# A change to a kernel

A Trainium2 kernel in raw Bass. Each change is traced through the code before it is run; then its result is given, and at the end why.

## The inputs

From the reference program:

~~~python
kernel_name = 'mk_xattn_ffn_d1_seqx_r2_d04c1f'
~~~

The reference program's inputs, by name, type and shape:

~~~text
x: float32 [8, 512, 512]
ctx_1024: float32 [8, 77, 512]
mask_BxSxS2_bk1: bool [8, 512, 77]
L0_xattn_W_merge: float32 [512, 512]
L0_xattn_b_merge: float32 [512]
L0_ffn_sim_matrix: float32 [512, 16]
L0_ffn_gates: float32 [16]
L0_ffn_q_proj: float32 [16, 512, 64]
L0_ffn_k_proj: float32 [16, 512, 64]
L0_ffn_v_proj: float32 [16, 512, 64]
L0_ffn_o_proj: float32 [16, 64, 512]
~~~

## The kernel

This version passes the check below. Parts that the changes do not touch are left out, as marked.

~~~python
from contextlib import ExitStack
import concourse.bass as bass
from concourse import mybir
ALU = mybir.AluOpType
ACT = mybir.ActivationFunctionType
AX = mybir.AxisListType
F32 = mybir.dt.float32
F32R = mybir.dt.float32r
U8 = mybir.dt.uint8
U32 = mybir.dt.uint32
P = 128
NEG_INF = -1.0e9
CAUSAL_FILL = -1.0e30
LN_EPS = 1e-5
NORM_FLOOR = 1e-12
HEAD_SCALE = 0.125
# ... lines 17 to 44 left out
GATES_1_SLOT, GATES_3_SLOT = 0, 1
ADD_AT = {0: (), 1: (0, 1), 2: (2,), 3: (3,), 4: (4,), 5: (5,), 6: (6,), 7: (7,)}
SUM_SLOT, NORM_SLOT, H_T_SLOT = 2, 4, 6
# ... lines 48 to 54 left out
SCORE_4_SLOT, ATT_4_SLOT = 3, 4
# ... lines 56 to 59 left out
class Seq:
# ... lines 61 to 65 left out
    def now(self):
        return self.base + self.k
# ... lines 68 to 79 left out
def cross_attention_then_experts_kernel(nc, x, x_t, ctx_in, mask, merge_t, bias, sim, gates, w_qkv, w_o, out):
    B, S, D = x.shape
    C = ctx_in.shape[1]
    E = sim.shape[1]
    DH = w_qkv.shape[2] // E // 3
    TILES = S // P
    KC = D // P
    Q3 = 3 * DH
# ... lines 88 to 92 left out
    N_TILES = B * TILES
# ... lines 94 to 99 left out
    with whole:
        def sb(name, shape, dt=F32):
            return whole.enter_context(nc.sbuf_tensor(name, shape, dt))
        def ps(name):
            return whole.enter_context(nc.psum_tensor(name, [P, 512], F32))
        def sem(name):
            return whole.enter_context(nc.semaphore(name))
# ... lines 107 to 138 left out
        neg_half = sb("neg_half", [P, TILES])
        eps = sb("eps", [P, 1])
# ... lines 141 to 144 left out
        room = sb("room", [P, C])
        att = pair("att", [P, TILES, CP])
        merge = pair("merge", [P, D])
# ... lines 148 to 155 left out
        X2 = sb("X2", [P, D])
        H = sb("H", [P, D])
        hT = [(sb(f"hT{p}_hi", [P, D], F32R), hT_lo_over[p]) for p in range(2)]
        acc = [sb(f"acc{k}", [P, Q3]) for k in range(2)]
        nat = [sb(f"nat{p}", [P, 5 * DH]) for p in range(2)]
        kT_lo = sb("kT_lo", [P, S], F32R)
        probs = [sb(f"probs{p}", [P, S]) for p in range(2)]
# ... lines 163 to 168 left out
        resid = [sb(f"resid{p}", [P, D]) for p in range(2)]
        RW = sb("RW", [P, TILES, E])
        stats = sb("b_stats", [P, 6])
        mv = sb("b_mv", [P, 2])
        pow_tmp = sb("pow_tmp", [P, 2])
        pow_out = [sb(f"pow_out{p}", [P, 2]) for p in range(2)]
# ... lines 175 to 180 left out
        top = sb("top", [P, 8])
        top_at = sb("top_at", [P, 8], U32)
        spare = sb("spare", [P, 2])
        gate_bias = sb("gate_bias", [P, 1])
# ... lines 185 to 190 stand in the diff
        x_first = [X2[:], resid[0][:], resid[1][:], spare_wo[:, 6, :], spare_wo[:, 5, :]]
        xt_first = [XT[0][:], XT[1][:], probs[0][:], probs[1][:], spare_wo[:, 4, :]]
        x_next, xt_next = spare_wo[:, 7, :], probs[0][:]
        merge_first = ([mixedT[n // 2][:, n % 2 * 2:n % 2 * 2 + 2, :].rearrange("p c l -> p (c l)") for n in range(4)],
# ... lines 195 to 202 left out
        psQ = [ps(f"psQ{k}") for k in range(4)]
# ... lines 204 to 232 left out
        ctx_raw_in, ctx_dumped, centred = sem("ctx_raw_in"), sem("ctx_dumped"), sem("centred")
        merge_in, G_part, G_hi, G_lo = sem("merge_in"), sem("G_part"), sem("G_hi"), sem("G_lo")
        cs_in, cs_hi, cs_lo = sem("cs_in"), sem("cs_hi"), sem("cs_lo")
# ... lines 236 to 242 stand in the diff
        qkv_summed, expert_added = sem("qkv_summed"), sem("expert_added")
        nat_ready = sem("nat_ready")
        v_hi, v_lo = sem("v_hi"), sem("v_lo")
# ... lines 246 to 248 left out
        mix_hi, mix_lo, mix_used = sem("mix_hi"), sem("mix_lo"), sem("mix_used")
        st_gates = sem("st_gates")
        spread_in, last_in = sem("spread_in"), [sem(f"last_in{u}") for u in range(4)]
# ... lines 252 to 258 stand in the diff
        def bodies(eng, body, seqs):
            body(0, True, False)
            body(1, True, True)
            with eng.Fori(0, LOOP) as n:
# ... lines 263 to 270 left out
        def is_first(b):
            return isinstance(b, int) and b == 0
        def live(n, limit_n):
            return not isinstance(n, int) or n < limit_n
        def first_tile(b, j):
            return is_first(b) and j == 0
        def is_whole(t1):
            return isinstance(t1, int) and t1 < WHOLE
        def job_lists(k, b, qkv, lead):
            j, g = divmod(k, PAIRS)
            prepare = qkv and live(TILES * b + j + 1, N_TILES)
            cross = qkv and live(TILES * b + j + X1_LEAD, N_TILES)
            own = k >= LEAD
            return j, g, prepare, cross, (qkv if own else lead), (b if own else b - 1)
        def first_col(g):
            return E if g == 0 else 0
        def last_batch(ab):
            return isinstance(ab, int) and ab == B - 1
# ... lines 289 to 297 left out
        def bank_jobs(k, b, qkv, lead):
            j, g, prepare, cross, attn, ab = job_lists(k, b, qkv, lead)
            return (["probs"] * (attn and job(PROBS_T_AT, k, b) is not None)
                    + ["score"] * (is_first(b) and k == SCORE_4_SLOT)
                    + ["sum"] * (prepare and g == SUM_SLOT)
                    + ["score"] * (cross and g == X1_SCORE_SLOT and not first_tile(b, j))
                    + ["h"] * (prepare and g == H_T_SLOT)
                    + ["score"] * (first_tile(b, j) and g == H_T_SLOT)
                    + ["qk"] * (tile_copies(k, b, qkv, lead) is not None)
# ... lines 307 to 329 left out
        with nc.Block() as block:
            @block.sync
            def _(sp):
                moves = Seq()
                sp.dma_start(ctx_first[0], ctx_in[0]).then_inc(ld_ctx[0], 16)
                for n in range(TILES):
# ... lines 336 to 338 left out
                    if n == 1:
                        sp.dma_start(bias_f, bias).then_inc(ld_bias, 16)
                        sp.dma_start(sim_f, sim.rearrange("(c p) e -> p c e", p=P)).then_inc(ld_sim, 16)
                for n in range(TILES):
                    sp.dma_start(merge_raw[:, n, :], merge_t[:, n * D:(n + 1) * D]).then_inc(ld_merge[n], 16)
# ... lines 344 to 350 left out
                def keep_x2(t):
                    sp.wait_ge(stats_ready, t + 1)
                    sp.dma_start(row(x2_dram, t), X2[:]).then_inc(st_x2, 16)
                def load_x2(t):
                    sp.wait_ge(st_x2, 16 * t)
                    sp.wait_ge(h_ready, t)
                    sp.dma_start(X2[:], row(x, t)).then_inc(x2_in, 16)
                def load_x1(t1, q, h_moved):
                    sp.wait_ge(moved, h_moved)
                    sp.dma_start(H[:], row(x, t1)).then_inc(x1_in, 16)
# ... lines 361 to 368 left out
                def store_gates(b, h, gates_moved):
                    gate = gates_dram[bass.ds(b, 1), h].rearrange("a e l -> (a e) l")
                    sp.wait_ge(moved_lo, gates_moved)
# ... lines 372 to 419 left out
                def body(b, qkv, lead):
                    for k in range(SLOTS):
                        j, g, prepare, cross, attn, ab = job_lists(k, b, qkv, lead)
# ... lines 423 to 435 left out
                        if prepare and g == SUM_SLOT + 1:
# ... lines 437 to 442 left out
                        if prepare and g == NORM_SLOT + 1 and live(t + 2, N_TILES):
                            load_x2(t + 2)
                        if is_first(b) and qkv and k in WO_LOAD_AT:
# ... lines 446 to 448 left out
                        if is_first(b) and qkv and k == 9:
# ... lines 450 to 458 left out
                        if attn and job(STORE_Y_AT, k, b) is not None:
# ... lines 460 to 470 left out
            def _(pool):
# ... lines 472 to 475 left out
                pool.memset(neg_half[:], -0.5).then_inc(pool_init, 1)
                pool.memset(eps[:], LN_EPS).then_inc(pool_init, 1)
                pool.memset(half_e, -0.5).then_inc(pool_init, 1)
                pool.wait_ge(pool_init, 5)
                def limits(t1, q, p):
                    pool.drain()
                    pool.tensor_scalar(room[:], MASK[:, q, :], -1.0, -3.0e38, ALU.add, ALU.mult)
                    pool.drain()
                    pool.tensor_scalar(limit[p][:], room[:], NEG_INF, None, ALU.add).then_inc(limit_ready, 1)
                def x1_power(t1, p):
# ... lines 486 to 494 stand in the diff
                    pool.tensor_tensor(pow_out[p][:, 0:1], pow_tmp[:, 0:1], neg_half[:, 0:1], ALU.pow
                                       ).then_inc(pow_done, 1)
                    if padded:
                        pool.tensor_scalar(pow_tmp[:, 1:2], mv[:, 1:2], float(D), None, ALU.mult)
                    pool.drain()
                    for _ in range(2):
                        pool.tensor_tensor(pow_tmp[:, 1:2], pow_tmp[:, 1:2], pow_out[p][:, 0:1], ALU.mult)
                        pool.drain()
                    pool.tensor_scalar(pow_tmp[:, 1:2], pow_tmp[:, 1:2], NORM_FLOOR ** 2, None, ALU.max)
                    pool.drain()
                    pool.tensor_tensor(pow_out[p][:, 1:2], pow_tmp[:, 1:2], neg_half[:, 0:1], ALU.pow
                                       ).then_inc(norm_done, 1)
                pool.wait_ge(ld_mask, 16)
                for n in range(TILES):
                    if n >= 2:
                        pool.wait_ge(x1_max_ready, n - 1)
                    limits(n, n, n % 2)
                    x1_power(n, n % 2)
                    if n == 1:
                        pool.wait_ge(ld_sim, 16)
                        pool.tensor_tensor(sim_sq, sim_f, sim_f, ALU.mult)
                        for width in (2, 1):
                            pool.drain()
                            last = pool.tensor_tensor(sim_sq[:, 0:width, :], sim_sq[:, 0:width, :],
                                                      sim_sq[:, width:2 * width, :], ALU.add)
# ... lines 520 to 527 left out
                limits(TILES, TILES, 0)
                x1_power(TILES, 0)
                powers(0, 0, padded=True)
# ... lines 531 to 533 left out
                                   base=0, pattern=[[-1, P]], channel_multiplier=1).then_inc(pool_init, 1)
                def body(b, qkv, lead):
                    for k in range(SLOTS):
                        j, g, prepare, cross, attn, ab = job_lists(k, b, qkv, lead)
# ... lines 538 to 553 stand in the diff
                moves = Seq()
                def centre(src, dump, n):
                    act.activation(dump, src, ACT.Copy, scale=-1.0 / D, accum_out=ctx_mean[:, 0:1]).then_inc(ctx_dumped, 1)
                    act.wait_ge(ctx_dumped, n + 1)
                    act.activation(src, src, ACT.Identity, bias=ctx_mean[:, 0:1]).then_inc(centred, 1)
                def copy_whole_ctx():
                    for c in (0, 2):
                        act.wait_ge(moved, moves.step())
                        act.activation(ctx_f[0][:, c:c + 2, 0:C], ctx_bank(psT[moves.bank()]), ACT.Copy
                                       ).then_inc(moved_lo, 1)
                def copy_ctx(chunks=(0, 2), whole=None):
                    for c in chunks:
                        act.wait_ge(moved, moves.step())
                        if whole is not None:
                            act.activation(whole[:, c:c + 2, 0:C], ctx_bank(psT[moves.bank()]), ACT.Copy
                                           ).then_inc(whole_ctx, 1)
                        act.activation(ctxT[:, c:c + 2, 0, 0:C], ctx_bank(psT[moves.bank()]), ACT.Copy
                                       ).then_inc(moved_hi, 1)
                def copy_rows(p):
                    act.wait_ge(moved, moves.step())
                    act.activation(hT[p][0][:], psT[moves.bank()][:], ACT.Copy).then_inc(moved_hi, 1)
                def turned_high(t1, p):
                    act.wait_ge(xt_in, 16 * (t1 - X1_LEAD + 1))
                    act.activation(hT[p][0][:], XT[p][:], ACT.Copy).then_inc(xt_hi, 1)
                def x1_exp(t1, p):
                    act.wait_ge(x1_max_ready, t1 + 1)
                    act.activation(sc[p][:], sc[p][:], ACT.Exp, bias=x1_max[p][:, 0:1], accum_out=x1_sum[p][:]
                                   ).then_inc(x1_exp_done, 1)
                def x1_high(t1, q, p, batch):
                    act.wait_ge(x1_inv_ready, t1 + 1)
                    if q == 0 and not is_first(batch):
                        act.wait_ge(G_part, TILES * batch)
                    act.activation(att[0][:, q, 0:C], sc[p][:], ACT.Copy, scale=x1_inv[p][:, 0:1]).then_inc(att_hi, 1)
                def slice_high(t):
                    act.wait_ge(cs_in, 16 * (t + 1))
                    act.activation(cs[0][0:C, :], cs_raw[0:C, :], ACT.Copy).then_inc(cs_hi, 1)
                def w_high(g):
                    act.wait_ge(ld_w[g], 16)
                    act.activation(Wv[0][:, :, w_cols(g)], W_raw[:, :, w_cols(g)], ACT.Copy).then_inc(w_hi, 1)
                def merge_high(n):
                    act.wait_ge(ld_merge[n], 16)
                    act.activation(merge_first[0][n], merge_raw[:, n, :], ACT.Copy).then_inc(merge_hi, 1)
                def G_high(n):
                    act.wait_ge(G_part, TILES * (n + 1))
                    act.activation(G[0][0:C, :], psO[0:C, :], ACT.Copy).then_inc(G_hi, 1)
                def load_spread(b, h):
# ... lines 600 to 602 left out
                    if not is_first(b) or h:
# ... lines 604 to 615 left out
                act.activation(bias_hi, bias_f, ACT.Copy).then_inc(bias_made, 1)
# ... lines 617 to 633 left out
                act.activation(gate_e, gate_e, ACT.Exp, scale=-1.0).then_inc(gate_e_made, 1)
# ... lines 635 to 641 left out
                act.activation(simn[0], sim_f, ACT.Copy).then_inc(sim_hi, 1)
# ... lines 643 to 651 left out
                def body(b, qkv, lead):
                    for k in range(SLOTS):
                        j, g, prepare, cross, attn, ab = job_lists(k, b, qkv, lead)
                        t = TILES * b + j
                        t1, p1, q1 = t + X1_LEAD, (j + 1) % 2, (j + 1) % TILES
                        if qkv and is_first(b) and k == SCORE_4_SLOT:
                            moves.step()
                        if qkv and is_first(b) and k == PAIRS:
                            act.wait_ge(pool_init, 8)
                            act.activation(ident_r[:], ident[:], ACT.Copy).then_inc(const_ready, 1)
                            act.activation(causal_r[:], causal_f, ACT.Copy).then_inc(const_ready, 1)
                        if qkv and is_first(b) and k in WO_AT:
                            n = WO_AT[k]
                            act.wait_ge(ld_wo[2 * n // OC], 16)
                            act.activation(Wo[0][:, n, :], Wo_raw[:, n, :], ACT.Copy).then_inc(wo_hi, 1)
                        if qkv and k == SPREAD_SLOT:
                            load_spread(b, 0)
                        if attn and job(SCALE_AT, k, b) is not None:
                            i = job(SCALE_AT, k, b)
                            rows = probs[i % 2][:, 0:(i + 1) * P]
                            act.wait_ge(inv_made, TILES * ab + i + 1)
                            act.activation(rows, rows, ACT.Copy, scale=p_inv[i % 2][:, 0:1]).then_inc(probs_scaled, 1)
                        if attn and job(PROBS_T_AT, k, b) is not None:
                            i = job(PROBS_T_AT, k, b)
                            act.wait_ge(moved, moves.step())
                            if not is_first(ab) or i >= 2:
                                act.wait_ge(valued, 2 * ab + i // 2)
                            act.activation(keys_of(probsT[i // 2][0], i),
                                           psT[moves.bank()][:, 0:(i + 1) * P].rearrange("p (s l) -> p s l", l=P),
                                           ACT.Copy).then_inc(moved_hi, 1)
                        if cross and g == X1_HIGH_SLOT and not is_whole(t1):
# ... lines 683 to 694 stand in the diff
                            act.wait_ge(moved, moves.step())
                            if not isinstance(b, int) or bt >= 1:
                                act.wait_ge(scored, TILES * bt)
                                act.wait_ge(valued, 2 * bt)
                            src = psT[moves.bank()][:, 0:2 * P].rearrange("p (a s) -> p a s", a=2)
                            act.activation(qkT[:, :, i * P:(i + 1) * P], src, ACT.Copy).then_inc(moved_hi, 1)
                            act.activation(V[0][:, i, :, :], v_twice(i), ACT.Copy).then_inc(v_hi, 1)
                        if qkv and k in GATES_T_AT:
                            moves.step()
                        if qkv and k == CENTRE_AT and live(b + 2, B):
                            act.wait_ge(ctx_raw_in, 16 * (b + 1))
                            centre(ctx_raw[0:C, :], probs[0][0:C, :], b + 2)
# ... lines 707 to 710 left out
                        if attn and job(MIX_AT, k, b) is not None:
# ... lines 712 to 714 left out
                            if not isinstance(m, int) or m >= 2:
                                act.wait_ge(mix_used, m - 1)
                            act.activation(mixedT[0][:, 2 * (u % 2):2 * (u % 2) + 2, :], spread[:, 2 * u:2 * u + 2, :], ACT.Copy
                                           ).then_inc(mix_hi, 1)
                        if attn and job(SCORES_AT, k, b) is not None:
                            i = job(SCORES_AT, k, b)
                            act.wait_ge(neg_max_ready, TILES * ab + i + 1)
                            act.activation(probs[i % 2][:, 0:(i + 1) * P], score_bank(i, ab)[:, 0:(i + 1) * P], ACT.Exp,
                                           bias=neg_mx[i % 2][:, 1:2], scale=HEAD_SCALE,
                                           accum_out=p_sum[i % 2][:]).then_inc(exp_done, 1)
                        if attn and job(VALUES_AT, k, b) is not None:
                            h = job(VALUES_AT, k, b)
                            act.wait_ge(valued, 2 * ab + h + 1)
                            act.activation(attT[:], value_bank(h, ab)[:, 0:2 * P], ACT.Copy).then_inc(attT_out, 1)
                        if qkv and g == GATES_1_SLOT:
# ... lines 730 to 739 stand in the diff
                            x1_high(t1, q1, p1, b + (j + X1_LEAD) // TILES)
                        if qkv and g == SLICE_SLOT and live(t + 2, N_TILES):
                            slice_high(t + 2)
                bodies(act, body, [(moves, MOVES)])
            @block.vector
            def _(dve):
                own, moves, his = Seq(), Seq(), Seq()
                def link(ins):
                    ins.then_inc(own_done, 1)
                    dve.wait_ge(own_done, own.step())
                def lo(dst, cols, dst_hi, view=None):
                    moves.step()
                    bank = psT[moves.bank()]
                    src = bank[:, cols] if view is None else view(bank)
                    dve.wait_ge(moved_hi, his.step())
                    dve.tensor_tensor(dst, src, dst_hi.bitcast(F32), ALU.subtract).then_inc(moved_lo, 1)
                def low_rows(p):
                    lo(hT[p][1][:], slice(0, D), hT[p][0][:])
                def turned_low(t1, p):
                    dve.wait_ge(xt_hi, t1 - WHOLE + 1)
                    dve.tensor_tensor(hT[p][1][:], XT[p][:], hT[p][0][:].bitcast(F32), ALU.subtract).then_inc(xt_lo, 1)
# ... lines 761 to 763 left out
                def x1_moments(t1, p, tile):
                    dve.bn_stats(x1_stats[:], tile)
                    dve.drain()
                    dve.bn_aggr(x1_mv[:], x1_stats[:])
                    dve.drain()
                    if not isinstance(t1, int) or t1 >= 2:
                        dve.wait_ge(x1_scale_ready, t1 - 1)
                    dve.tensor_scalar(x1_var[p][:], x1_mv[:, 1:2], LN_EPS, float(D), ALU.add, ALU.mult
                                      ).then_inc(x1_var_ready, 1)
                def x1_limit(t1, p):
                    dve.wait_ge(moved, moves.step())
                    bank = psT[moves.bank()]
                    if is_whole(t1):
                        dve.wait_ge(x1_scale_ready, t1 + 1)
                        dve.wait_ge(limit_ready, t1 + 1)
                        dve.scalar_tensor_tensor(out=sc[p][:], in0=bank[:, 0:C], scalar=x1_scale[p][:, 0:1],
                                                 in1=limit[p][:], op0=ALU.mult, op1=ALU.min).then_inc(moved_lo, 1)
                    else:
                        dve.tensor_copy(sc[p][:], bank[:, CP:CP + C])
                        dve.drain()
                        dve.tensor_tensor(sc[p][:], bank[:, 0:C], sc[p][:], ALU.add).then_inc(moved_lo, 1)
                        dve.drain()
                        dve.wait_ge(x1_scale_ready, t1 + 1)
                        dve.wait_ge(limit_ready, t1 + 1)
                        dve.scalar_tensor_tensor(out=sc[p][:], in0=sc[p][:], scalar=x1_scale[p][:, 0:1],
                                                 in1=limit[p][:], op0=ALU.mult, op1=ALU.min)
                    dve.drain()
# ... lines 791 to 794 left out
                def x1_low(t1, q, p):
                    dve.wait_ge(att_hi, t1 + 1)
                    dve.scalar_tensor_tensor(out=att[1][:, q, 0:C], in0=sc[p][:], scalar=x1_inv[p][:, 0:1],
                                             in1=att[0][:, q, 0:C].bitcast(F32), op0=ALU.mult, op1=ALU.subtract
                                             ).then_inc(att_lo, 1)
                def slice_low(t):
                    dve.wait_ge(cs_hi, t + 1)
                    dve.tensor_tensor(cs[1][0:C, :], cs_raw[0:C, :], cs[0][0:C, :].bitcast(F32), ALU.subtract
                                      ).then_inc(cs_lo, 1)
                def w_low(g):
                    dve.wait_ge(w_hi, g + 1)
                    cols = w_cols(g)
                    dve.tensor_tensor(Wv[1][:, :, cols], W_raw[:, :, cols], Wv[0][:, :, cols].bitcast(F32),
                                      ALU.subtract).then_inc(w_lo, 1)
                def merge_low(n):
                    dve.wait_ge(merge_hi, n + 1)
                    dve.tensor_tensor(merge_first[1][n], merge_raw[:, n, :], merge_first[0][n].bitcast(F32), ALU.subtract
                                      ).then_inc(merge_lo, 1)
                def G_low(n):
                    dve.wait_ge(G_hi, n + 1)
                    dve.tensor_tensor(G[1][0:C, :], psO[0:C, :], G[0][0:C, :].bitcast(F32), ALU.subtract).then_inc(G_lo, 1)
                def add_x2(t):
                    n = moves.step()
                    dve.wait_ge(moved, n)
                    if t is not None:
                        dve.wait_ge(x2_in, 16 * t)
                    dve.tensor_tensor(X2[:], psT[moves.bank()][:], X2[:], ALU.add).then_inc(moved_lo, 1)
                    return n
                def row_stats(n, padded=False):
                    dve.wait_ge(moved_lo, n)
                    dve.bn_stats(stats[:], X2[:])
                    dve.drain()
                    last = dve.bn_aggr(mv[:], stats[:])
                    if padded:
# ... lines 829 to 838 stand in the diff
                                             in1=neg_sig[:], op0=ALU.mult, op1=ALU.add)
                    dve.drain()
                def gates_1(t):
                    link(dve.max(top[:], logit[:]))
                    dve.tensor_scalar(gate_bias[:], top[:, 0:1], -1.0, 0.0, ALU.mult, ALU.min).then_inc(gate_in_ready, 1)
                    dve.max_index(top_at[:], top[:], logit[:])
                    link(dve.tensor_scalar(none_open[:], top[:, 0:1], 0.0, -1.0, ALU.is_le, ALU.mult))
                    link(dve.tensor_scalar(spare[:], top_at[:, 0:2], -float(E), none_open[:, 0:1], ALU.add, ALU.mult))
                def gates_3(t, j):
                    dve.wait_ge(gate_exp_ready, t + 1)
                    link(dve.scalar_tensor_tensor(out=weight[:], in0=logit[:], scalar=0.0, in1=gate_exp[:],
                                                  op0=ALU.is_gt, op1=ALU.mult))
                    for n in range(2):
                        link(dve.scalar_tensor_tensor(out=weight[:], in0=rev[:], scalar=spare[:, n:n + 1], in1=weight[:],
                                                      op0=ALU.is_equal, op1=ALU.add))
                    link(dve.tensor_reduce(gate_sum[:], weight[:], AX.X, ALU.add))
                    link(dve.reciprocal(gate_inv[:], gate_sum[:]))
                    dve.tensor_scalar(RW[:, j, :], weight[:], gate_inv[:, 0:1], None, ALU.mult).then_inc(rw_ready, 1)
                def add_experts(b, j, g):
                    n = SLOTS * b + PAIRS * j + g
                    dve.wait_ge(qkv_summed, n + 1)
                    if g == 0:
                        dve.wait_ge(rw_ready, TILES * b + j + 1)
                    for e in range(2):
                        src = psQ[g % 4][:, first_col(g) + e * Q3:first_col(g) + (e + 1) * Q3]
                        w = RW[:, j, 2 * g + e:2 * g + e + 1]
# ... lines 865 to 873 stand in the diff
                dve.memset(cs[0][:].bitcast(F32), 1.0)
                dve.memset(cs[1][:].bitcast(F32), 0.0).then_inc(dve_init, 1)
                dve.wait_ge(pool_init, 5)
                dve.wait_ge(ld_x[0], 16)
# ... lines 878 to 883 left out
                dve.tensor_tensor(bias_lo, bias_f, bias_hi.bitcast(F32), ALU.subtract).then_inc(bias_made, 1)
# ... lines 885 to 908 left out
                link(dve.tensor_scalar(gate_e, gate_e, 1.0, None, ALU.add))
                link(dve.reciprocal(gate_e, gate_e))
                link(dve.tensor_scalar(neg_sig[:], gate_e, -1.0, None, ALU.mult))
                slice_low(0)
                G_low(0)
                dve.wait_ge(sim_rooted, 1)
                for c in range(KC):
                    last = dve.tensor_tensor(sim_f[:, c, :], sim_f[:, c, :], sim_rn, ALU.mult)
# ... lines 917 to 919 left out
                x2_moved = add_x2(None)
                row_stats(x2_moved, padded=True)
                dve.wait_ge(sim_hi, 1)
                dve.tensor_tensor(simn[1], sim_f, simn[0].bitcast(F32), ALU.subtract).then_inc(sim_lo, 1)
                low_ctx()
                normalise(0, 0)
                w_low(0)
# ... lines 927 to 933 stand in the diff
                        t = TILES * b + j
                        tp = j % 2
                        t1, p1, q1 = t + X1_LEAD, (j + 1) % 2, (j + 1) % TILES
                        if attn and job(INVERT_AT, k, b) is not None:
# ... lines 938 to 940 left out
                            if not isinstance(b, int) or a >= 2:
                                dve.wait_ge(probs_scaled, a - 1)
                            dve.reciprocal(p_inv[i % 2][:], p_sum[i % 2][:]).then_inc(inv_made, 1)
                        if qkv and g == GATES_1_SLOT:
                            dve.wait_ge(qkv_summed, SLOTS * b + k + 1)
                            read_logits(t, tp)
                            gates_1(t)
                        if qkv and g == GATES_3_SLOT:
# ... lines 949 to 963 stand in the diff
                            if g == ATT_4_SLOT + 1:
                                x1_low(TILES, 0, 0)
                            if g == ATT_4_SLOT + 2:
                                dve.wait_ge(x1_in, 32)
                                x1_moments(t1, p1, x_next)
                        if is_first(b) and qkv and k == PAIRS + 1:
                            x1_low(X1_LEAD, 1, 1)
                        if qkv and g == PAIRS - 1:
                            dve.wait_ge(expert_added, 2 * (SLOTS * b + k + 1))
                            qk_of = [a[:, 0:2 * DH].rearrange("p (a d) -> p a d", a=2).unsqueeze(2).broadcast_to(
                                [P, 2, 2, DH]) for a in acc]
                            dve.tensor_tensor(nat[tp][:, 0:4 * DH].rearrange("p (a r d) -> p a r d", a=2, r=2),
                                              qk_of[0], qk_of[1], ALU.add).then_inc(nat_ready, 1)
                            dve.tensor_tensor(nat[tp][:, 4 * DH:5 * DH], acc[0][:, 2 * DH:Q3], acc[1][:, 2 * DH:Q3],
                                              ALU.add).then_inc(nat_ready, 1)
                        if qkv and is_first(b) and k in WO_AT:
                            n = WO_AT[k]
                            dve.wait_ge(wo_hi, n + 1)
                            dve.tensor_tensor(Wo[1][:, n, :], Wo_raw[:, n, :], Wo[0][:, n, :].bitcast(F32),
                                              ALU.subtract).then_inc(wo_lo, 1)
                        if attn and job(Y_AT, k, b) is not None:
# ... lines 985 to 991 left out
                            dve.tensor_tensor(resid[i % 2][:], project_banks(i // 2, ab)[i % 2][:], resid[i % 2][:], ALU.add
                                              ).then_inc(y_ready, 1)
                        if attn and job(SCORES_AT, k, b) is not None:
# ... lines 995 to 998 left out
                            dve.tensor_scalar(neg_mx[i % 2][:, 1:2], neg_mx[i % 2][:, 0:1], HEAD_SCALE, None, ALU.mult
                                              ).then_inc(neg_max_ready, 1)
                        if attn and job(PROBS_T_AT, k, b) is not None:
                            i = job(PROBS_T_AT, k, b)
                            lo(keys_of(probsT[i // 2][1], i), None, keys_of(probsT[i // 2][0], i),
                               lambda bank: bank[:, 0:(i + 1) * P].rearrange("p (s l) -> p s l", l=P))
                        if cross and g == X1_HIGH_SLOT and not is_whole(t1):
# ... lines 1006 to 1011 stand in the diff
                            low_rows((j + 1) % 2)
                        n = tile_copies(k, b, qkv, lead)
                        if n is not None:
# ... lines 1015 to 1018 left out
                            dve.tensor_tensor(kT_lo[:, cols], psT[moves.bank()][:, P:2 * P],
                                              qkT[:, 1, cols].bitcast(F32), ALU.subtract)
                            dve.tensor_tensor(qkT[DH:P, 0, cols], psT[moves.bank()][DH:P, 0:P],
                                              qkT[DH:P, 0, cols].bitcast(F32), ALU.subtract).then_inc(moved_lo, 1)
                            dve.wait_ge(v_hi, TILES * bt + n + 1)
                            dve.tensor_tensor(V[1][:, n, :, :], v_twice(n), V[0][:, n, :, :].bitcast(F32),
                                              ALU.subtract).then_inc(v_lo, 1)
                        if qkv and k in GATES_T_AT:
                            n = 2 * b + GATES_T_AT[k]
                            dve.wait_ge(moved, moves.step())
                            if not is_first(b) or GATES_T_AT[k]:
                                dve.wait_ge(st_gates, 16 * n)
                            dve.tensor_copy(gatesT[:], psT[moves.bank()][0:E, 0:2 * P]).then_inc(moved_lo, 1)
# ... lines 1032 to 1035 left out
                        if attn and job(MIX_LO_AT, k, b) is not None:
                            h, u = job(MIX_LO_AT, k, b)
                            dve.wait_ge(mix_hi, 2 * TILES * ab + 4 * h + u + 1)
                            dve.tensor_tensor(mixedT[1][:, 2 * (u % 2):2 * (u % 2) + 2, :], spread[:, 2 * u:2 * u + 2, :],
                                              mixedT[0][:, 2 * (u % 2):2 * (u % 2) + 2, :].bitcast(F32), ALU.subtract
                                              ).then_inc(mix_lo, 1)
                        if attn and job(MIX_AT, k, b) is not None:
# ... lines 1043 to 1045 left out
                            else:
                                dve.wait_ge(spread_in, 32 * (2 * ab + h + 1))
                            dve.wait_ge(attT_out, 2 * ab + h + 1)
                            pair_of = spread[:, 2 * u:2 * u + 2, :]
# ... lines 1050 to 1063 stand in the diff
                            slice_low(t + 2)
                bodies(dve, body, [(own, OWN_STEPS), (moves, MOVES), (his, HIS)])
            @block.tensor
            def _(pe):
                moves, his = Seq(), Seq()
                def next_bank(ready, value, has_high=True):
# ... lines 1070 to 1072 left out
                    if not isinstance(n, int) or n >= 3:
                        pe.wait_ge(moved_lo, n - 2)
# ... lines 1075 to 1081 left out
                def move_ctx(tile, n, chunks=(0, 2)):
                    for c in chunks:
                        bank = ctx_bank(next_bank(centred, n + 1, has_high=not (isinstance(n, int) and n == 0)))
# ... lines 1085 to 1096 left out
                def x1_whole_score(n):
# ... lines 1098 to 1103 left out
                    if n == 0:
                        pe.wait_ge(moved_lo, 2)
# ... lines 1106 to 1122 left out
                def keep_busy(turns):
                    for _ in range(turns):
                        pe.transpose(psQ[3][:, 0:P], ident[:], ident[:])
# ... lines 1126 to 1143 left out
                move_rows(H, h_ready, 1)
                keep_busy(BUSY["rows"])
                since_h, since_qk = [0], [0]
                def body(b, qkv, lead):
                    qk_moved = {2: moves.now() - since_qk[0]}
                    probs_moved = {}
                    for k in range(SLOTS):
                        j, g, prepare, cross, attn, ab = job_lists(k, b, qkv, lead)
                        t = TILES * b + j
                        tp = j % 2
                        if qkv:
                            n = SLOTS * b + k
                            if k == 0:
                                pe.wait_ge(moved_lo, moves.now() - since_h[0])
                            elif g == 0:
                                pe.wait_ge(moved_lo, h_moved)
                            if is_first(b) and k == 0:
# ... lines 1161 to 1167 stand in the diff
                                    last = pe.matmul(psQ[g % 4][:, 0:first_col(g) + PW], a[:, c * P:(c + 1) * P],
                                                     w[:, c, E + g * PW - first_col(g):E + (g + 1) * PW],
                                                     start=(c == 0 and m == 0), stop=(c == KC - 1 and m == 2))
                            last.then_inc(qkv_summed, 1)
                        if attn and job(PROBS_T_AT, k, b) is not None:
                            i = job(PROBS_T_AT, k, b)
                            bank = next_bank(probs_scaled, TILES * ab + i + 1)
                            for s in range(i + 1):
                                last = pe.transpose(bank[:, s * P:(s + 1) * P], probs[i % 2][:, s * P:(s + 1) * P],
                                                    ident[:])
                            last.then_inc(moved, 1)
                            probs_moved[i] = moves.now()
                        if qkv and is_first(b) and k == SCORE_4_SLOT:
                            x1_whole_score(TILES)
                        if prepare and g == SUM_SLOT:
                            sum_x2(t + 1, b + (j + 1) // TILES)
                        if cross and g == X1_SCORE_SLOT and not first_tile(b, j):
                            x1_score(t + X1_LEAD, (j + 1) % 2)
                        if prepare and g == H_T_SLOT:
                            move_rows(H, h_ready, t + 2)
                            h_moved, h_count = moves.now(), moves.k
                        if first_tile(b, j) and g == H_T_SLOT:
                            x1_whole_score(X1_LEAD)
                        i = tile_copies(k, b, qkv, lead)
                        if i is not None:
# ... lines 1193 to 1197 left out
                            qk_moved[i], qk_count = moves.now(), moves.k
                        if qkv and k in GATES_T_AT:
                            h = GATES_T_AT[k]
                            bank = next_bank(rw_ready, TILES * b + 2 * h + 2, has_high=False)
                            for s in range(2):
                                last = pe.transpose(bank[0:E, place(s)], RW[:, 2 * h + s, :], ident[:])
# ... lines 1204 to 1206 left out
                        if attn and job(SCORES_AT, k, b) is not None:
# ... lines 1208 to 1210 left out
                            elif last_batch(ab) and i == 3:
                                pass
                            elif i % 2 == 1:
                                pe.wait_ge(exp_done, TILES * ab + i)
                            elif i == 2 or not is_first(ab):
                                pe.wait_ge(y_ready, TILES * ab + i)
                            pe.wait_ge(moved_lo, qk_moved[i])
# ... lines 1218 to 1228 left out
                        if attn and job(VALUES_AT, k, b) is not None:
                            h = job(VALUES_AT, k, b)
                            pe.wait_ge(exp_done, TILES * ab + 2 * h + 2)
                            pe.wait_ge(moved_lo, probs_moved[2 * h + 1])
# ... lines 1233 to 1250 left out
                        if attn and job(PROJECT_AT, k, b) is not None:
                            h, u, parts = job(PROJECT_AT, k, b)
                            h2 = 2 * ab + h
                            if u == 0 and parts[0] == 0:
                                pe.wait_ge(wo_lo, OC)
                                pe.wait_ge(attT_out, h2 + 1)
                                if h == 0:
                                    pe.wait_ge(G_lo, min(ab + 2, B) if isinstance(ab, int) else ab + 2)
# ... lines 1259 to 1277 left out
def kernel(x, ctx_1024, mask_BxSxS2_bk1, L0_xattn_W_merge, L0_xattn_b_merge, L0_ffn_sim_matrix, L0_ffn_gates,
# ... lines 1279 to 1283 left out
    E, D, DH = L0_ffn_q_proj.shape
# ... lines 1285 to 1287 left out
    qkv = _np.stack([_np.asarray(w) for w in (L0_ffn_q_proj, L0_ffn_k_proj, L0_ffn_v_proj)], 2)
# ... lines 1289 to 1312 left out
~~~

## The check

Each version is built for the chip and then run in the instruction-level simulator with its race detector on. The run must end, and the outputs must be finite and agree with the reference within bounds. A version can fail by a data race, a semaphore race, a deadlock, NaN or inf, wrong values, a read of memory that it has not written, or a refusal by the build. The simulator fills memory that was never written with NaN and refuses most reads of bytes that still belong to an earlier tile.

## Change 1, to the kernel above

~~~diff
--- before.py
+++ after.py
@@ -185,6 +185,8 @@
         none_open = sb("none_open", [P, 1])
         gate_sum = sb("gate_sum", [P, 1])
         gate_inv = sb("gate_inv", [P, 1])
+        row_mean = sb("row_mean", [P, 1])
+        row_sum = sb("row_sum", [P, 1])
         ctx_first = [spare_wo[0:C, n, :] for n in range(2)]
         centre_dump = spare_wo[0:C, 2, :]
         bias_f, bias_lo, bias_hi = spare_wo[0:1, 3, :], merge[1][0:1, :], kT_lo[0:1, :]
@@ -236,7 +238,7 @@
         x2_in, st_x2 = sem("x2_in"), sem("st_x2")
         res_in = [sem(f"res_in{p}") for p in range(2)]
         y_out = [sem(f"y_out{p}") for p in range(2)]
-        stats_ready = sem("stats_ready")
+        stats_ready, mean_made = sem("stats_ready"), sem("mean_made")
         pow_done, norm_done = sem("pow_done"), sem("norm_done")
         h_ready = sem("h_ready")
         moved, moved_hi, moved_lo = sem("moved"), sem("moved_hi"), sem("moved_lo")
@@ -252,7 +254,7 @@
         mix_made = sem("mix_made")
         even_projected, y_ready = sem("even_projected"), sem("y_ready")
         gate_in_ready, gate_exp_ready, rw_ready = sem("gate_in_ready"), sem("gate_exp_ready"), sem("rw_ready")
-        own_done = sem("own_done")
+        own_done, pair_scaled = sem("own_done"), sem("pair_scaled")
         MOVES, HIS, OWN_STEPS = 24, 14, 4 * (3 + 5) + 4
         LOOP = B - 4
         PLACED = 32
@@ -486,9 +488,14 @@
                     pool.wait_ge(x1_var_ready, t1 + 1)
                     pool.tensor_tensor(x1_scale[p][:], x1_var[p][:], neg_half[:, 0:1], ALU.pow
                                        ).then_inc(x1_scale_ready, 1)
-                def powers(t, p, padded=False):
+                def powers(t, p, padded=False, squares=False):
                     pool.wait_ge(stats_ready, t + 1)
-                    if not padded:
+                    if squares:
+                        pool.drain()
+                        pool.tensor_scalar(pow_tmp[:, 0:1], row_sum[:], 1.0 / D, LN_EPS, ALU.mult, ALU.add)
+                        pool.tensor_scalar(pow_tmp[:, 1:2], row_sum[:], 1.0, None, ALU.mult)
+                        pool.drain()
+                    elif not padded:
                         pool.tensor_tensor(pow_tmp[:, 0:1], mv[:, 1:2], eps[:], ALU.add)
                         pool.tensor_scalar(pow_tmp[:, 1:2], mv[:, 1:2], float(D), None, ALU.mult)
                         pool.drain()
@@ -538,16 +545,13 @@
                         t = TILES * b + j
                         t1, p1 = t + X1_LEAD, (j + 1) % 2
                         if prepare and g == SUM_SLOT:
-                            powers(t + 1, (j + 1) % 2, padded=first_tile(b, j))
+                            powers(t + 1, (j + 1) % 2, squares=first_tile(b, j))
                         if cross and g == X1_MOMENTS_SLOT:
                             pool.wait_ge(x1_in, 32 * (t1 - X1_LEAD + 1))
                             pool.wait_ge(x1_max_ready, t1 - 1)
-                            if first_tile(b, j):
-                                limits(t1, (j + 1) % TILES, p1)
-                                x1_power(t1, p1)
-                            else:
-                                x1_power(t1, p1)
-                                limits(t1, (j + 1) % TILES, p1)
+                            pool.tensor_tensor(room[:, 0:1], neg_half[:, 0:1], eps[:], ALU.add)
+                            limits(t1, (j + 1) % TILES, p1)
+                            x1_power(t1, p1)
                 bodies(pool, body, [])
             @block.scalar
             def _(act):
@@ -683,12 +687,20 @@
                             turned_high(t1, p1)
                         if prepare and g == SUM_SLOT:
                             moves.step()
+                        if first_tile(b, j) and g == SUM_SLOT:
+                            act.wait_ge(moved_lo, moves.now())
+                            act.activation(probs[1][:], X2[:], ACT.Copy, scale=-1.0 / D, accum_out=row_mean[:]
+                                           ).then_inc(mean_made, 1)
+                            act.wait_ge(mean_made, 1)
+                            act.activation(probs[1][:], X2[:], ACT.Square, bias=row_mean[:, 0:1], accum_out=row_sum[:]
+                                           ).then_inc(stats_ready, 1)
                         if cross and g == X1_SCORE_SLOT and not first_tile(b, j):
                             moves.step()
                         if prepare and g == H_T_SLOT:
                             copy_rows((j + 1) % 2)
                         if first_tile(b, j) and g == H_T_SLOT:
                             moves.step()
+                            x1_high(TILES, 0, 0, 1)
                         i = tile_copies(k, b, qkv, lead)
                         if i is not None:
                             bt = b - 1 if k <= LATE_QK else b
@@ -730,10 +742,13 @@
                             act.wait_ge(gate_in_ready, t + 1)
                             act.activation(gate_exp[:], logit[:], ACT.Exp, bias=gate_bias[:, 0:1]
                                            ).then_inc(gate_exp_ready, 1)
+                        if first_tile(b, j) and g == GATES_3_SLOT:
+                            act.wait_ge(rw_ready, 1)
+                            for e in range(2):
+                                act.activation(acc[e][:], psQ[0][:, first_col(0) + e * Q3:first_col(0) + (e + 1) * Q3],
+                                               ACT.Copy, scale=RW[:, 0, e:e + 1]).then_inc(pair_scaled, 1)
                         if qkv and is_first(b) and k == SCORE_4_SLOT:
                             x1_exp(TILES, 0)
-                        if qkv and is_first(b) and k == ATT_4_SLOT:
-                            x1_high(TILES, 0, 0, 1)
                         if cross and g == (PAIRS - 1 if first_tile(b, j) else X1_SCORE_SLOT):
                             x1_exp(t1, p1)
                         if cross and g == (PAIRS - 1 if first_tile(b, j) else X1_INV_SLOT):
@@ -829,10 +844,10 @@
                         dve.drain()
                         last = dve.tensor_scalar(pow_tmp[:, 0:1], mv[:, 1:2], LN_EPS, None, ALU.add)
                     last.then_inc(stats_ready, 1)
-                def normalise(t, p):
+                def normalise(t, p, neg_mean=None):
                     dve.wait_ge(pow_done, t + 1)
-                    dve.tensor_scalar(H[:], X2[:], mv[:, 0:1], pow_out[p][:, 0:1], ALU.subtract, ALU.mult
-                                      ).then_inc(h_ready, 1)
+                    mean, op = (mv[:, 0:1], ALU.subtract) if neg_mean is None else (neg_mean, ALU.add)
+                    dve.tensor_scalar(H[:], X2[:], mean, pow_out[p][:, 0:1], op, ALU.mult).then_inc(h_ready, 1)
                 def read_logits(t, p):
                     dve.wait_ge(norm_done, t + 1)
                     dve.scalar_tensor_tensor(out=logit[:], in0=psQ[0][:, 0:E], scalar=pow_out[p][:, 1:2],
@@ -865,9 +880,14 @@
                         if g == 0:
                             dve.tensor_scalar(acc[e][:], src, w, None, ALU.mult).then_inc(expert_added, 1)
                         else:
-                            dve.wait_ge(expert_added, 2 * n + e - 1)
+                            onto_scaled = first_tile(b, j) and g == 1
+                            if onto_scaled:
+                                dve.wait_ge(pair_scaled, 2)
+                            else:
+                                dve.wait_ge(expert_added, 2 * n + e - 1)
                             dve.scalar_tensor_tensor(out=acc[e][:], in0=src, scalar=w, in1=acc[e][:],
-                                                     op0=ALU.mult, op1=ALU.add).then_inc(expert_added, 1)
+                                                     op0=ALU.mult, op1=ALU.add
+                                                     ).then_inc(expert_added, 3 if onto_scaled and e == 0 else 1)
                 dve.memset(ctxT[:].bitcast(F32), 0.0)
                 for part in range(2):
                     dve.memset(att[part][:].bitcast(F32), 0.0)
@@ -927,7 +947,6 @@
                 low_rows(0)
                 for g in range(1, 4):
                     w_low(g)
-                slice_low(1)
                 def body(b, qkv, lead):
                     for k in range(SLOTS):
                         j, g, prepare, cross, attn, ab = job_lists(k, b, qkv, lead)
@@ -949,15 +968,20 @@
                             gates_3(t, j)
                         if first_tile(b, j) and g == PAIRS - 1:
                             x1_limit(t1, p1)
+                        if first_tile(b, j) and g < 2:
+                            w_low(g + 4)
+                        if first_tile(b, j) and g == 1:
+                            slice_low(1)
                         for n in ADD_AT[g] if qkv else []:
-                            add_experts(b, j, n)
+                            if not (first_tile(b, j) and n == 0):
+                                add_experts(b, j, n)
                         if first_tile(b, j):
-                            if g < 3:
+                            if g == 2:
                                 w_low(g + 4)
                             if g == SCORE_4_SLOT:
-                                normalise(1, 1)
                                 x1_limit(TILES, 0)
                                 w_low(PAIRS - 1)
+                                normalise(1, 1, row_mean[:, 0:1])
                             if g == ATT_4_SLOT:
                                 x1_invert(TILES, 0)
                                 low_rows(1)
@@ -1006,6 +1030,8 @@
                             turned_low(t1, p1)
                         if prepare and g == SUM_SLOT:
                             x2_moved = add_x2(t + 1)
+                        if prepare and g == NORM_SLOT and not first_tile(b, j):
+                            normalise(t + 1, 1 - tp)
                         if cross and g == X1_SCORE_SLOT and not first_tile(b, j):
                             x1_limit(t1, p1)
                         if prepare and g == H_T_SLOT and not first_tile(b, j):
@@ -1050,14 +1076,13 @@
                             dve.tensor_tensor(pair_of, pair_of, attT[:].unsqueeze(1).broadcast_to([P, 2, 2 * P]), ALU.mult
                                               ).then_inc(mix_made, 1)
                         if prepare and g == SUM_SLOT:
-                            row_stats(x2_moved, padded=first_tile(b, j))
+                            if not first_tile(b, j):
+                                row_stats(x2_moved)
                         if cross and g == X1_MOMENTS_SLOT and not first_tile(b, j):
                             dve.wait_ge(x1_in, 32 * (t + 1))
                             x1_moments(t1, p1, H[:])
                         if cross and g == (PAIRS - 1 if first_tile(b, j) else X1_INV_SLOT):
                             x1_invert(t1, p1)
-                        if prepare and g == NORM_SLOT and not first_tile(b, j):
-                            normalise(t + 1, 1 - tp)
                         if cross and g == X1_LOW_SLOT and not first_tile(b, j):
                             x1_low(t1, q1, p1)
                         if qkv and g == SLICE_SLOT and live(t + 2, N_TILES):
@@ -1161,7 +1186,9 @@
                                 pe.wait_ge(sim_lo, 1)
                             if is_first(b) and k < PAIRS:
                                 pe.wait_ge(w_lo, k + 1)
-                            if not isinstance(b, int) or n >= 4:
+                            if is_first(b) and k == 4:
+                                pe.wait_ge(pair_scaled, 2)
+                            elif not isinstance(b, int) or n >= 4:
                                 pe.wait_ge(expert_added, 2 * (n - 3))
                             for c in range(KC):
                                 for m, (a, w) in enumerate(products(hT[tp], Wv)):
~~~

### Trace

1. Hunks in order.
- Buffers `row_mean`, `row_sum`, both [P,1].
- Semaphores `mean_made`, `pair_scaled`.
- Pool `powers`: a `squares` branch reading `row_sum`, writing `pow_tmp`.
- Pool body: `squares=first_tile`; a write of `room[:, 0:1]`; `limits` before `x1_power` on all tiles.
- Scalar slot 2: Copy and Square of `X2` into `probs[1]`, with `mean_made` and `stats_ready`. `x1_high(TILES,...)` moves from slot 4 to slot 6.
- Scalar slot 1: both `acc[e]` scaled from `psQ[0]`.
- Vector: `normalise` takes a negated mean; `add_experts` waits `pair_scaled` and increments `expert_added` by 3; `slice_low(1)` and two `w_low` move; the slot-3 order changes; `row_stats` is dropped on the first tile; the general `normalise` moves up.
- Tensor: at k=4 the wait is on `pair_scaled`.

2. Row statistics. Is `X2` complete before the Copy? The scalar queue does `moves.step()` for the sum and then `act.wait_ge(moved_lo, moves.now())`. The vector queue's `add_x2` takes the same move number n and increments `moved_lo` after writing `X2`. Earlier counts belong to earlier moves, so n means this add. Closed.

3. The dump `probs[1]` is also `xt_first[3]`, read by a whole-row score of tile 3. Could that read still be in flight? `sum_x2(1)` is issued at slot 2, after the prologue scores; matmuls complete in program order, and `moved_lo` n follows that sum's `moved`. Uses of `probs[1]` in left-out lines cannot be followed. The Square rewrites the dump only after `mean_made` 1, which also makes `row_mean` visible as bias. The Trainium skill's Vector engine page warns that a ScalarE accumulator output used by the next op is stale without a semaphore; `act.wait_ge(mean_made, 1)` supplies it.

4. Arithmetic. The Copy accumulates -x/D, giving -mean. The Square is func(in + bias), giving the sum of (x-mean)². Pool forms `row_sum/D + LN_EPS`, and puts `row_sum` in column 1, equal to the old var·D. Then column 1 is multiplied twice by `pow_out`, as in the ordinary path. `padded` is False, so no second scaling by D happens. `normalise(1, 1, row_mean[:, 0:1])` uses ALU.add with -mean. Correct values. `eps` and `mv` are not needed for this row.

5. `stats_ready` now has two incrementing engines. Value 1 is the vector queue's row 0, 2 the Square, 3 the vector queue's row 2. Can row 2 come before the Square? `add_x2(2)` needs `x2_in` 32, whose load waits `h_ready`; row 1's `h_ready` needs `pow_done` 2, hence `stats_ready` 2. The chain is closed. `keep_x2(1)` also waits 2, when `X2` is only being read.

6. Pair 0 on the scalar queue. `rw_ready` 1 comes from `gates_3(0)`, behind the vector wait on `qkv_summed`, so `psQ[0]` is summed and `RW` written. Does the vector engine read bank `psQ[0]` at the same time? `read_logits` finished before `rw_ready`; pair 0 is skipped in `ADD_AT[1] = (0, 1)`, and pair 1 reads `psQ[1]`. The tensor queue rewrites `psQ[0]` at k=4 only after `pair_scaled` 2. No bank meeting there.

7. The removed pair-0 call carried `dve.wait_ge(rw_ready, 1)`. Is `RW` then read unguarded by pair 1? It waits `pair_scaled` 2, and both scalings follow the scalar wait on `rw_ready` 1. That orders the read, and `acc` too.

8. Count of `expert_added`: pair 1 adds 3, then 1, total 4. Pair 2 waits 2·2+0-1=3 and 2·2+1-1=4, so each waits for its own `acc`. Tensor k=5 waits 4, k=6 waits 6, k=7 waits 8. Pairs 2 to 7 add 12 more, total 16; the `nat` add waits 2·(7+1)=16. Middle batches keep the old totals. An increment of 3 on a compute instruction: the Trainium skill's overview says compute semaphores increment by 1, which reads as a contrast with the 16 of a DMA; no printed line shows a refusal. A small risk remains.

9. Does the first body deadlock? Scalar slot 1 needs `gates_3` (vector slot 1), which needs `gate_exp_ready` (scalar slot 0). Vector pair 1 needs scalar slot 1 and `qkv_summed` 2. Scalar slot 2 needs `add_x2`, vector slot 2, which needs tensor slot 2. Vector slot 3 does `x1_limit(TILES, 0)`, `w_low(7)`, then waits `pow_done` 2 from Pool, fed by scalar slot 2. None points forward.

10. `x1_high(TILES)` at scalar slot 6: vector `x1_low(TILES)` at slot 5 waits `att_hi` 5. Is there a cycle? Before `x1_high` stands `copy_rows(1)`, needing `move_rows` of tensor slot 6. That needs `h_ready` 2 (vector slot 3), `expert_added` 6 (slot 2), and `w_lo` 7 (slots 0 to 2). Vector slot 4's `low_rows(1)` already waits for that very `copy_rows` through `moved_hi`, so slot 5 waits no further round. `x1_inv_ready` 5 is given before `low_rows(1)`. `att_hi` order stays 5 then 6, as tile 5's `x1_high` is at slot 7. No cycle.

11. `w_low`: prologue 0 to 3, slot 0 gives 4, slot 1 gives 5, slot 2 gives 6, slot 3 gives 7. The `w_lo` order is unchanged. `slice_low(1)` runs at slot 1 after `cs_hi` 2, before the sum of slot 2 that needs it; any SP wait on it in the left-out prologue lines cannot be checked. Later writing of `cs[1]` only loosens the hazard with sum 0.

12. Pool. Does `room[:, 0:1]` collide with the previous `limits` read of `room`? Between them lies a `powers` call with drains; after it `limits` begins with `pool.drain()`. Its value is overwritten. `limits` still follows `x1_max_ready` t1-1, so `limit[p]` is free, and `x1_power` keeps its own wait on `x1_var_ready`.

13. General `normalise` earlier in slot 4. It writes `H`, which `x1_moments(t1, p1, H[:])` reads. If the moments slot were also 4, the order would flip; its number is left out. `x1_limit` at `X1_SCORE_SLOT` stands before the moments in a body and needs their scale, so moments lie in a strictly earlier slot than score. That alone does not fix them below 4, but nothing printed puts them at 4. `pow_done` t+2 comes from Pool's slot-2 call, fed by `row_stats` of slot 2, so the wait is satisfiable.

14. Operands: `Copy` with a [P,1] scale and accumulator output already occur in the kernel, and `Square` is a cheap function. All PSUM accesses are by scalar or vector. The new tiles are a few bytes.

15. Weighing: every traced chain closes. The riskiest new access is the scalar read of `psQ[0]` and hand-over of `acc`, closed by `dve.wait_ge(pair_scaled, 2)` and the tensor wait at k=4. Unseen remain the moments slot and other uses of `probs[1]`. The forecast is that the version will pass.

Verdict before the run: it passes the check (chance of passing: 80 in 100).

### Result

The version passed the check.

## Why change 1 passed

A near version failed with a semaphore race:

~~~text
SemaphoreRace: DVE (I-2176) waits for semaphore $188 expert_added >= 2, which can be met by Activation (I-1216) (incremented it to 2) and also by DVE (I-2174) (incremented it to 3): on hardware the wait may pass after either.
~~~

From that version to this one (the hunks that bear on the fault; 4 others are left out):

~~~diff
--- before.py
+++ after.py
@@ -746,5 +747,5 @@
                             for e in range(2):
                                 act.activation(acc[e][:], psQ[0][:, first_col(0) + e * Q3:first_col(0) + (e + 1) * Q3],
-                                               ACT.Copy, scale=RW[:, 0, e:e + 1]).then_inc(expert_added, 1)
+                                               ACT.Copy, scale=RW[:, 0, e:e + 1]).then_inc(pair_scaled, 1)
                         if qkv and is_first(b) and k == SCORE_4_SLOT:
                             x1_exp(TILES, 0)
~~~

The change hands pair 0 of the first tile to the scalar queue, so two engines now feed `acc`. It could most easily have broken in the count that guards the hand-over.

In the near version both scalings incremented `expert_added`, and pair 1 waited `2 * n + e - 1`: 1 for `acc[0]`, 2 for `acc[1]`. After the first scaling the vector queue could pass its wait for 1, add onto `acc[0]` and increment as well. The count then reaches 2 from either the second scaling or that add, so `acc[1]` may be read before it is scaled. The message names this wait, `expert_added >= 2`, with Activation I-1216 and DVE I-2174 as the two sources.

Here only the scalar queue increments `pair_scaled`, twice, and pair 1 does `dve.wait_ge(pair_scaled, 2)`. Only the second scaling can bring it to 2. `expert_added` is left to the vector queue alone. Its first increment of 3, `3 if onto_scaled and e == 0 else 1`, restores the old totals: 3, then 4, which pair 2 awaits. The tensor queue takes `pe.wait_ge(pair_scaled, 2)` at k=4 before it rewrites `psQ[0]`.

The rule comes from the message: a wait must not be satisfiable by an increment that it did not count and that is ordered neither after the wait nor after the increments that the wait counted.

The trace in hindsight. The forecast was right. Steps 6 to 8 decided it: `pair_scaled` 2 covers both scalings, `psQ[0]` and `RW`, and the `expert_added` totals recount as 3, 4 and 16, with tensor waits of 4, 6 and 8. They did not spell out the race of a shared counter, though step 5 tested that kind of fault on `stats_ready` and closed it by the `x2_in`, `h_ready`, `pow_done` chain. Step 3 rested on left-out uses of `probs[1]`, step 11 on left-out prologue lines, step 13 on a left-out slot number. The pass settles all three for the simulator, and also that the build accepts the increment of 3 left open in step 8; a chip run is not run.

To carry over. When part of an accumulation moves to another engine, list every engine that increments the counter its consumer waits on, and check that no increment made between the hand-over waits can stand in for the awaited one; then recount the later waits on the old counter.
